# A change to a kernel

A Trainium2 kernel in raw Bass. Each change is traced through the code before it is run; then its result is given, and at the end why.

## The kernel

This version passes the check below. Parts that the changes do not touch are left out, as marked.

~~~python
from contextlib import ExitStack
import numpy as np
import concourse.bass as bass
from concourse import mybir
F32 = mybir.dt.float32
F32R = mybir.dt.float32r
I32 = mybir.dt.int32
U8 = mybir.dt.uint8
BF16 = mybir.dt.bfloat16
ALU = mybir.AluOpType
ACT = mybir.ActivationFunctionType
AX = mybir.AxisListType.X
P = 128
NB = 8
S = 512
NT = 4
D = 256
H = 16
DH = 64
NN = NB * NT
# ... lines 21 to 26 left out
E8, M = 8, 128
NS_E = 2 * NN + E8
CAP = NN * P
F = 512
NS_H = NN + E8 - 1
ROW = D + 2
class Dry:
# ... lines 34 to 38 left out
    def value_load(self, *a, **k):
        return 0
class Counts:
    def __init__(self, nc, ctx):
        self.nc, self.ctx = nc, ctx
        self.sem, self.value, self.real = {}, {}, False
        self.idle, self.over, self.count, self.landed = {True: [], False: []}, set(), {}, []
# ... lines 46 to 55 left out
    def did(self, name, *key):
        step = 16 if name[:2] in ("d_", "i_") else 1
        if not self.real:
            if name not in self.sem:
                self.begin(name)
            assert name not in self.over, name
            i = self.sem[name][0]
            self.count[i] += step
            assert key not in self.value[name], (name, key)
            self.value[name][key] = self.count[i]
        return self.sem[name][1], step
    def mark(self):
        self.landed.append([(name, *list(v)[-1]) for name, v in self.value.items() if name[:2] in ("d_", "i_")])
    def retire(self, last, kept=()):
        for name in list(self.sem):
            if name not in self.over and self.born[name] <= last and not name.startswith(kept):
                self.over.add(name)
                self.idle[name[:2] == "i_"].append(self.sem[name])
# ... lines 74 to 76 left out
    def wait_ge(self, *conds):
        if not self.c.real:
            return
        want = {}
        flat = list(conds)
        while flat:
            x = flat.pop(0)
            if isinstance(x, list):
                flat = x + flat
            elif x is not None:
                i, sem = self.c.sem[x[0]]
                v = self.c.value[x[0]][x[1:]]
                if v > max(self.seen.get(i, 0), want.get(i, (0, 0))[0]):
                    want[i] = (v, sem)
        for i, (v, sem) in want.items():
            self.e.wait_ge(sem, v)
            self.seen[i] = v
class Cell:
    def __init__(self, ap, *over):
        self.ap, self.over = ap, list(over)
class Use:
    def __init__(self, i, cell):
        self.i, self.ap, self.room = i, cell.ap, cell.over
class Ring:
    def __init__(self, cells):
        self.cells = [c if isinstance(c, Cell) else Cell(c) for c in cells]
        self.n, self.taken = 0, {}
    def take(self, key, *over):
        if key not in self.taken:
            i = self.n % len(self.cells)
            self.n += 1
            self.taken[key] = Use(i, self.cells[i])
            self.cells[i].over = list(over)
        return self.taken[key]
    def of(self, key):
        return self.taken[key] if key in self.taken else Use(0, self.cells[0])
# ... lines 113 to 117 left out
        at = (self.pos + 31) // 32 * 32
# ... lines 119 to 130 left out
def at(name, *key):
    return (name, *key)
# ... lines 133 to 194 left out
def head_steps(b):
# ... lines 196 to 198 left out
    for i in range(NT + 3):
        parts = []
        if i >= 3:
            parts.append((head_back(b, i - 3), 3))
        if i < NT:
            parts.append((head_front(b, i), 2))
        if 1 <= i <= NT:
            parts.append((head_middle(b, i - 1), 11))
# ... lines 207 to 217 left out
def order_one():
# ... lines 219 to 244 left out
    for m in range(last + 2):
        if m >= half and m - half < CLEARS:
            out.append(("clear", m - half))
        if m == FOLD_AT:
            out.append(("fold_value",))
        if m % half == 1 and m // half + 1 < NB:
            side.append([pre_steps(m // half + 1), 0.18, 0.0])
        if m >= half + 2 and (m - 2) % half == 0:
# ... lines 253 to 255 left out
            side.append(hd)
# ... lines 257 to 265 left out
def setup_one(k, nc, ins):
    k.split = (k.hi - 160000) // 32 * 32
    sb, top = Arena(nc, k.base, k.split), Arena(nc, k.split, k.hi)
# ... lines 269 to 280 left out
    k.bias = top("bias", [P, H, 1280])
# ... lines 282 to 316 left out
    k.ob.cells[0].over = [at("nvwo_mm", 0)]
# ... lines 318 to 321 left out
    for cell in k.prod.cells:
        cell.over = [at("wn1", 0), at("wn1", 1)]
    for step, *key in k.order1 + k.tail1:
        if step in ("hs", "hv"):
# ... lines 326 to 331 left out
    k.rS = Ring([k.ps[:, i, :] for i in (0, 1, 2, 3)])
    k.rM = Ring([k.ps[:, i, :] for i in (4, 7)])
    k.acc = [k.ps[:, i, :] for i in (5, 6)]
# ... lines 335 to 337 left out
def sync_one(k, sp, w):
    ins, did = k.ins, k.c.did
# ... lines 340 to 343 left out
    once("ident", cols(k.ident), ins["c_ident"])
# ... lines 345 to 353 left out
def sync_rest(k, sp):
    ins, did = k.ins, k.c.did
# ... lines 356 to 367 left out
    once("bq", cols(k.bq), row(ins["attn_bq"]))
# ... lines 369 to 373 left out
    once("bout", cols(k.bout), row(ins["attn_bout"]))
def sync_one_steps(k, sp, w, order):
    ins, did = k.ins, k.c.did
# ... lines 377 to 407 left out
def tensor_one(k, pe, w, order):
    did, ident = k.c.did, k.ident
    for step, *key in order:
        if step == "turn_x":
# ... lines 412 to 414 left out
            for t in range(NT):
                w.wait_ge(at("norm_x", b, t))
                i = pe.transpose(m.ap[:, t * P:(t + 1) * P], k.xin[:, t, c * P:(c + 1) * P], ident[:, :])
# ... lines 418 to 465 left out
                          start=False, stop=True, tile_position=(DH * j, 0)).then_inc(*did("S", b, p, t, j))
        elif step == "turn_p":
# ... lines 468 to 473 left out
            for j, (kt, t) in enumerate(LOTS[lot]):
                w.wait_ge(at("exp", b, h // 2, t, h % 2))
                i = pe.transpose(m.ap[:, j * P:(j + 1) * P], pb[:, SEG[t] + kt * P:SEG[t] + (kt + 1) * P], ident[:, :])
            i.then_inc(*did("T", b, h, lot))
        elif step == "turn_r":
# ... lines 479 to 481 left out
            for t in range(NT):
                i = pe.transpose(r.ap[:, t * P:(t + 1) * P], k.rcw.of((b, p)).ap[:, t, :], ident[:, :])
# ... lines 484 to 504 left out
        elif step == "pn_turn":
# ... lines 506 to 509 left out
            for j in range(2):
                i = pe.transpose(m.ap[0:2 * HB, j * P:(j + 1) * P], pn.ap[:, j, :, :].rearrange("p u h -> p (u h)"), ident[:, :])
# ... lines 512 to 522 left out
        elif step == "turn_h":
# ... lines 524 to 526 left out
            for t in range(NT):
                i = pe.transpose(m.ap[:, t * P:(t + 1) * P], k.hn[:, t, c * P:(c + 1) * P], ident[:, :])
# ... lines 529 to 548 left out
        elif step == "turn_o":
# ... lines 550 to 553 left out
            for c in range(2):
                i = pe.transpose(m.ap[:, c * P:(c + 1) * P], o.ap[:, c * P:(c + 1) * P], ident[:, :])
# ... lines 556 to 564 left out
def vector_one(k, dv, w, order):
    did = k.c.did
    rM, rS = k.rM, k.rS
    for step, *key in order:
# ... lines 569 to 607 left out
        elif step == "score":
# ... lines 609 to 614 left out
            for j in range(2):
                h = 2 * p + j
                w.wait_ge(at("S", b, p, t, j))
                dv.tensor_tensor_reduce(pb.ap[:, j, SEG[t]:SEG[t] + n], rS.of(("S", b, p, t, j)).ap[:, 0:n],
                                        k.bias[:, h, CAUSAL[t]:CAUSAL[t + 1]], -1.0, sn.ap[:, t, h:h + 1], ALU.add, ALU.min,
# ... lines 620 to 660 left out
        elif step in ("hs", "hv"):
# ... lines 662 to 694 left out
    did = k.c.did
# ... lines 696 to 731 left out
def load_bias(k, e, g):
    fv = k.ins["fside"].rearrange("h (t p) k -> t p h k", p=P)
    for t in range(NT):
        e.dma_start(k.bias[:, 2 * g:2 * g + 2, CAUSAL[t]:CAUSAL[t + 1]],
                    fv[t][:, 2 * g:2 * g + 2, 0:P * (t + 1)]).then_inc(*k.c.did(f"d_bias{g}", t))
def scalar_one(k, ac, w, order):
    did = k.c.did
    rM, rS = k.rM, k.rS
    for step, *key in order:
# ... lines 741 to 745 left out
        elif step == "norm_x":
            b, n = key[0], k.lnx[0]
            w.wait_ge(at("lnx_nm", b))
            for t in range(NT):
                ac.activation(k.xin[:, t, :], k.xin[:, t, :], ACT.Identity, bias=k.nmr[:, t:t + 1],
# ... lines 751 to 784 left out
        elif step == "soft":
# ... lines 786 to 788 left out
            for j in range(2):
                part = pb.ap[:, j, ALL[t][0]:ALL[t][1]]
                w.wait_ge(at("ttr", b, p, t, j))
                ac.activation(part, part, ACT.Exp, bias=ms[:, 0, j, t:t + 1], scale=-1.0,
# ... lines 793 to 814 left out
        elif step == "lat":
# ... lines 816 to 819 left out
            ac.activation(k.latT[0:DH, :], rM.of(("lat", b)).ap[0:DH, :], ACT.Identity, bias=k.bd[:, :]).then_inc(*did("latT", b))
# ... lines 821 to 838 left out
def gpsimd_one(k, po, w, order):
    did = k.c.did
    for step, *key in order:
        if step == "causal":
            g = key[0]
            w.wait_ge(at(f"d_bias{g}", NT - 1))
            for t in range(NT):
                d = k.bias[:, 2 * g:2 * g + 2, CAUSAL[t] + P * t:CAUSAL[t + 1]]
# ... lines 847 to 862 left out
        elif step in ("hs", "hv"):
# ... lines 864 to 885 left out
def order_tail():
# ... lines 887 to 901 left out
    for n, part in enumerate(two):
        out += part + chain[:1]
        chain = chain[1:]
        if n % 4 != 3:
            out.append(next(share))
# ... lines 907 to 920 left out
def setup_two(k, nc, ins):
    sb, low = Arena(nc, k.split, k.hi), Arena(nc, k.base + 17 * 1024, k.split)
# ... lines 923 to 930 left out
    k.before = sb("ew_before", [P, E8, E8])
# ... lines 932 to 967 left out
    k.bank = [Cell(k.ps[:, i, :]) for i in range(8)]
    k.rR, k.rL, k.rG = Ring([k.bank[0], k.bank[5], k.bank[6]]), Ring(k.bank[2:3]), Ring([k.bank[1], k.bank[3]])
    k.rC = Ring(k.bank[0:1])
    k.rU, k.rD = Ring([k.bank[5], k.bank[6]]), Ring(k.bank[0:1])
# ... lines 972 to 990 left out
def sync_two(k, sp, w, order):
    did, ins = k.c.did, k.ins
    def load(name, i, dst, src):
        sp.dma_start(dst, src).then_inc(*did("d_" + name, i))
    for step, *key in order:
        if step == "e_weights":
            load("router", 0, cols(k.wt), ins["moe_wt"].rearrange("(c p) e -> p c e", p=P))
            load("router", 1, cols(k.wg), ins["moe_wg"])
            load("router", 2, cols(k.cT), ins["condT"][:, 0:NB])
            load("router", 3, cols(k.before), ins["c_before"])
            for b in range(NB - 1):
                w.wait_ge([at(f"d_x1_{t % 2}", b, t) for t in range(NT)])
                load(f"ex1_{b}", 0, k.ex1[:, b * NT:(b + 1) * NT, :], k.x1d[b * NT:(b + 1) * NT].rearrange("t p d -> p t d"))
            load("shared", 0, cols(k.sg), ins["sh_gate"].rearrange("(c p) m -> p c m", p=P))
            load("shared", 1, cols(k.su), ins["sh_up"].rearrange("(c p) m -> p c m", p=P))
            load("shared", 2, cols(k.sd), ins["sh_down"].rearrange("(c p) m -> p c m", p=P))
            load("tables", 0, cols(k.upper), ins["c_upper"])
            load("tables", 1, cols(k.thr), ins["c_thr"][:, 0:2 * NN])
            load("tables", 2, cols(k.iota), ins["c_iota"][:, 0:NS_E])
            load("tables", 3, cols(k.place), ins["c_place"])
            load("ec2", 0, cols(k.ec2), row(ins["ln2_b"]))
        elif step == "mha_load":
            w.wait_ge(at("x1", NB - 1, NT - 1))
            load("mw", 0, cols(k.mwqk), ins["wi_qk"].rearrange("(c p) n -> p c n", p=P))
            load("mw", 7, cols(k.mwv), ins["wi_v"].rearrange("(c p) n -> p c n", p=P))
            load("mw", 1, cols(k.mbqk), ins["bi_qk"])
            load("mw", 2, cols(k.mbv), row(ins["bi"][2 * D:3 * D]))
            load("mw", 3, cols(k.mwo), ins["wo2"].rearrange("(c p) n -> p c n", p=P))
            load("mw", 4, cols(k.mbo), row(ins["bo2"]))
            load("mw", 5, cols(k.mg1), row(ins["ln1_g"]))
            load("mw", 6, cols(k.mb1), row(ins["ln1_b"]))
            w.wait_ge(at("d_yd0", 0))
            load("m_x0", 0, cols(k.mx), k.yd[0:NT].rearrange("t p d -> p t d"))
# ... lines 1024 to 1035 left out
        elif step == "keep":
            b = key[0]
            w.wait_ge(at("e_keep", b))
            load("x1c", b, k.x1c[b * NT:(b + 1) * NT].rearrange("t p d -> p t d"), k.ex1[:, b * NT:(b + 1) * NT, :])
# ... lines 1040 to 1045 left out
def tensor_two(k, pe, w, order):
    did, ident = k.c.did, k.ident
    for step, *key in order:
# ... lines 1049 to 1052 left out
        elif step == "r_turn":
            b = key[0]
            for c in range(2):
                m = route_ring(k, b).take(("turn", b, c), at("e_xT", b, c))
                w.wait_ge(at(f"d_ex1_{b}", 0) if b < NB - 1 else at("x1", b, NT - 1), m.room)
                for t in range(NT):
                    i = pe.transpose(m.ap[:, t * P:(t + 1) * P], k.ex1[:, b * NT + t, c * P:(c + 1) * P], ident[:, :])
# ... lines 1060 to 1067 left out
        elif step == "r_back":
# ... lines 1069 to 1075 left out
            for t in range(NT):
                n = b * NT + t - LOT[g][0]
                i = pe.transpose(m.ap[:, n * E8:(n + 1) * E8], l.ap[:, t * P:(t + 1) * P], ident[0:E8, 0:E8])
# ... lines 1079 to 1109 left out
        elif step == "mha_load":
            for i, cell in ((4, k.rM.cells[0]), (7, k.rM.cells[1])):
                k.bank[i].over = list(cell.over)
            k.rR.cells, k.rR.n = [k.bank[0], k.bank[4]], 0
            k.rD.cells, k.rD.n = [k.bank[7], k.bank[2]], 0
        elif step == "expert":
            j = key[0]
            if j < NS_E // 2:
# ... lines 1118 to 1122 left out
                for u in range(2):
                    for c in range(2):
                        i = pe.transpose(m.ap[:, (2 * u + c) * P:(2 * u + c + 1) * P], x.ap[:, u, c * P:(c + 1) * P], ident[:, :])
                i.then_inc(*did("e_sT_t", j))
            if 0 <= j - 1 < NS_E // 2:
                n = j - 1
                w.wait_ge(at("e_te1", 0))
                for u in range(2):
                    k.ereg[n, u] = pe.value_load(k.tei[0:1, 2 * n + u:2 * n + u + 1], min_val=0, max_val=E8 - 1)
                t, m = k.esT.of(n), k.rG.take(("e", n), at("e_ml", n))
                w.wait_ge(at("e_sT", n), at("d_gu", 2 * E8 - 1), m.room)
                for u in range(2):
                    for c in range(2):
                        i = pe.matmul(m.ap[:, u * D:(u + 1) * D], t.ap[:, u, c, :],
                                      k.gu[:, bass.ds(k.ereg[n, u], 1), c * D:(c + 1) * D].rearrange("p o f -> p (o f)"),
                                      start=(c == 0), stop=(c == 1))
                i.then_inc(*did("e_gu", n))
            if 0 <= j - 3 < NS_E // 2:
# ... lines 1141 to 1143 left out
                for u in range(2):
                    i = pe.matmul(m.ap[:, u * D:(u + 1) * D], a.ap[:, u, :],
                                  k.dn[:, bass.ds(k.ereg[n, u], 1), :].rearrange("p o f -> p (o f)"), start=True, stop=True)
                i.then_inc(*did("e_o", n))
            if 0 <= j - 2 < NS_E // 2:
# ... lines 1149 to 1151 left out
                for u in range(2):
                    i = pe.transpose(m.ap[:, u * P:(u + 1) * P], q.ap[:, 0, u, :], ident[:, :])
                i.then_inc(*did("e_aT_t", n))
def vector_two(k, dv, w, order):
    did = k.c.did
    for step, *key in order:
# ... lines 1158 to 1164 left out
        elif step in ("r_soft", "r_rank", "r_cnt", "r_oh"):
            route(k, dv, w, step, key[0])
        elif step == "gate":
# ... lines 1168 to 1170 left out
            col = lambda i: k.esm[:, i, n0:n1]
# ... lines 1172 to 1180 left out
            dv.tensor_tensor(col(3), gates[0], gates[1], ALU.add).then_inc(*did("gate_s", g, 0))
            w.wait_ge(at("gate_s", g, 0))
            dv.tensor_scalar(col(3), col(3), 1e-20, None, ALU.add).then_inc(*did("gate_s", g, 1))
            w.wait_ge(at("gate_s", g, 1))
            dv.reciprocal(col(2), col(3)).then_inc(*did("gate_s", g, 2))
            w.wait_ge(at("gate_s", g, 2))
            for u in range(2):
                dv.tensor_tensor(gates[u], gates[u], col(2), ALU.mult)
# ... lines 1189 to 1224 left out
def count(k, dv, w, g):
    did = k.c.did
# ... lines 1227 to 1239 left out
    inc, exc, row = c[a], c[1 - a], c[2]
# ... lines 1241 to 1255 left out
    dv.tensor_tensor(row[:, :, :], exc[:, :, :], wide8(k.place[:, 0:E8], n), ALU.add).then_inc(*did("c_row", g, 0))
    w.wait_ge(at("c_row", g, 0))
    dv.tensor_tensor(row[:, :, :], row[:, :, :], oh, ALU.mult).then_inc(*did("c_row", g, 1))
    w.wait_ge(at("c_row", g, 1))
    dv.tensor_reduce(k.spos[:, n0:n1, :].rearrange("p t u -> p (t u)"), row[:, :, :], AX, ALU.add).then_inc(*did("c_row", g, 2))
# ... lines 1261 to 1264 left out
    did = k.c.did
# ... lines 1266 to 1299 left out
def places(k, dv, w, g):
    did = k.c.did
    n0, n1 = LOT[g]
    n, row = 2 * (n1 - n0), k.cum[g][2]
    oh = k.oh[:, n0:n1, :, :].rearrange("p t u x -> p (t u) x")
    w.wait_ge(at("s_base", 0))
    dv.tensor_tensor(row[:, :, :], k.exc[g][:, :, :], wide8(k.tot[:, 3, :], n), ALU.add).then_inc(*did("p_row", g, 0))
    w.wait_ge(at("p_row", g, 0))
    dv.tensor_tensor(row[:, :, :], row[:, :, :], oh, ALU.mult).then_inc(*did("p_row", g, 1))
    w.wait_ge(at("p_row", g, 1))
    dv.tensor_reduce(k.spos[:, n0:n1, :].rearrange("p t u -> p (t u)"), row[:, :, :], AX, ALU.add).then_inc(*did("p_row", g, 2))
    w.wait_ge(at("p_row", g, 2))
    dv.tensor_copy(k.epos[:, :].rearrange("p (u t) -> p t u", u=2)[:, n0:n1, :], k.spos[:, n0:n1, :]).then_inc(*did("e_posi", g))
def route(k, dv, w, step, g):
    did = k.c.did
# ... lines 1315 to 1317 left out
    col = lambda i: k.esm[:, i, n0:n1]
    wide = lambda i: k.esm[:, i, n0:n1].unsqueeze(2).broadcast_to([P, GT, E8])
    c0, c1 = k.cmp[:, 0, 0:GT, :, :], k.cmp[:, 1, 0:GT, :, :]
    if step == "r_soft":
        w.wait_ge(at("e_lgc", g))
        dv.tensor_reduce(col(0), lv, AX, ALU.max).then_inc(*did("r_s", g, 0))
        w.wait_ge(at("r_s", g, 0))
        dv.tensor_tensor(lv, lv, wide(0), ALU.subtract).then_inc(*did("r_s", g, 1))
    elif step == "r_rank":
        w.wait_ge(at("r_exp", g))
        dv.tensor_reduce(col(1), lv, AX, ALU.add).then_inc(*did("r_r", g, 0))
        w.wait_ge(at("r_r", g, 0))
        dv.reciprocal(col(2), col(1)).then_inc(*did("r_r", g, 1))
# ... lines 1331 to 1351 left out
def scalar_two(k, ac, w, order):
    did = k.c.did
    for step, *key in order:
# ... lines 1355 to 1362 left out
        elif step == "r_score":
# ... lines 1364 to 1366 left out
            ac.activation(l.ap[:, :], route_ring(k, b).of(("score", b)).ap[0:E8, :], ACT.Identity, bias=k.cs[:, b:b + 1], scale=0.5).then_inc(*did("e_lgT", b))
# ... lines 1368 to 1402 left out
def gpsimd_two(k, po, w, order):
    did = k.c.did
    for step, *key in order:
        if step == "scatter":
            n = key[0]
            w.wait_ge(at("c_pos", lot(n // NT)), at("d_ze", CLEARS - 1), at(f"d_ex1_{n // NT}", 0) if n < NN - NT else at("x1", NB - 1, NT - 1))
            for u in range(2):
                po.indirect_dma_start(k.xed, bass.IndirectOffsetOnAxis(ap=k.sposi[:, n, u:u + 1], axis=0),
                                      k.ex1[:, n, :], None).then_inc(*did("i_sc", n, u))
        elif step == "expert":
            j = key[0]
            def fetch(n):
                x = k.exs.of(n)
                w.wait_ge(at("gix", 0), at("i_sc", NN - 1, 1), x.room)
                for u in range(2):
                    po.indirect_dma_start(x.ap[:, u, :], None, k.xed,
                                          bass.IndirectOffsetOnAxis(ap=k.gix[:, 2 * n + u:2 * n + u + 1], axis=0)).then_inc(*did(f"i_exs{n % 4}", n, u))
# ... lines 1420 to 1445 left out
def period(b):
# ... lines 1447 to 1456 left out
    for s in range(SLOTS):
# ... lines 1458 to 1460 left out
        if 0 <= b < NB and i < SLOTS * NB:
            out[s].append(("m_st", b, g, t, 1 - half))
        elif b == NB - 1 and half == 0:
            out[s] += [("m_st", b, g, t, 1), ("m_st", b, g, t, 0)]
        if 0 <= i < SLOTS * NB:
            out[s].append(("m_max",) + score(i))
        v = n - 3
        if v >= 0 and v % 2 == 0 and v // 32 < NB:
            out[s].append(("m_av", v // 32, v % 32 // 8, v % 8 // 2))
            if v % 8 == 6:
                out[s].append(("m_of", v // 32, v % 32 // 8))
        if s % 8 == 3 and 0 <= n - 11 < 32 * NB:
            out[s].append(("m_back", (n - 11) // 32, (n - 11) % 32 // 8))
        if s % 8 == 4 and 0 <= n + 4 < 32 * NB:
            out[s].append(("m_split", (n + 4) // 32, (n + 4) % 32 // 8))
# ... lines 1476 to 1485 stand in the diff
        out[3].append(("h_load", 0))
        out[17].append(("h_load", 1))
        for i in range(HLOT[0][1] // NT):
            for j, x in enumerate(("h_turn", "h_score", "h_back")):
                out[6 + 3 * i + j].append((x, i))
        out[25].append(("h_gate", 0))
        out[27].append(("h_count", 0))
    if b < 0:
        del out[:FIRST]
    if b == NB:
        del out[4:]
        out[2].append(("h_turn", NB - 2))
        out.append(last_rows(iter([("h_scatter", n) for n in range(*HLOT[0])])))
# ... lines 1499 to 1508 left out
    out += [("f_out", b, 1), ("h_gate", 1), ("f_norm", b, 0)] + some(1)
    out += [("f_out", b, 2), ("f_norm", b, 1)] + some(1) + [("f_out", b, 3), ("f_norm", b, 2), ("f_norm", b, 3)]
    return out + [("h_turn", b), ("h_count", 1)] + list(lots) + [("h_scatter", n) for n in range(*HLOT[1])]
def order_three():
    out = [("m_init",)] + [x for part in fetch_steps(0).values() for x in part]
    out += [("m_fill",), ("p_turn", 0, 0), ("p_turn", 0, 1), ("p_x", 1)]
    out += [("p_qk", 0, 0, 0), ("p_qk", 0, 0, 1), ("p_gather", 1, 0), ("p_qk", 0, 1, 0), ("p_qk", 0, 1, 1), ("p_gather", 1, 1)]
    out += [("p_v", 0, 0), ("p_v", 0, 1), ("m_banks",)] + period(-1)
    for b in range(NB + 1):
        out += period(b)
    out += [("h_score", NB - 1), ("h_back", NB - 1), ("h_gate", HLAST), ("h_count", HLAST)]
    return out + [("h_scatter", n) for n in range(*HLOT[HLAST])] + [("h_slots",)]
# ... lines 1521 to 1528 stand in the diff
    k.myg = Ring([sb(f"m_yg{i}", [P, D]) for i in range(4)])
    at_q = sb.pos
    sb.pos += 4 * S * 4
    ring = [[None] * 6 for _ in range(3)]
    at_cells = {}
    for pair in ((2, 3), (4, 5), (0, 1)):
        if pair == (4, 5):
            sb.pos += 2 * S * 4
        at_cells[pair] = sb.pos
        for cells, name in zip(ring, ("m_qa", "m_qb", "m_kb")):
            for i in pair:
                cells[i] = sb(f"{name}{i}", [P, S], F32R)
    k.qa, k.qb, k.kb = [Ring(cells) for cells in ring]
    at_v = sb.pos
    k.va = Ring([sb(f"m_va{i}", [P, NT, H, 32]) for i in range(2)])
    for i in range(2):
        k.va.cells[i].over = [at("m_va1", i)]
    k.mmx = Ring([sb(f"m_mx{i}", [P, NT, P]) for i in range(2)])
    for i in range(2):
        k.mmx.cells[i].over = [at("m_mx0", i)]
# ... lines 1549 to 1553 left out
    k.of = sb("m_of", [P, S])
# ... lines 1555 to 1560 left out
    k.qM, k.qS = Ring([k.ps[:, 6, :]]), Ring([k.ps[:, 0:2, :], k.ps[:, 2:4, :]])
    k.qE, k.qO = Ring([k.ps[:, 4:6, :]]), Ring([k.ps[:, 7, :]])
    k.qL = Ring(k.qS.cells[1:2])
    k.qP = Ring([k.ps[:, i, :] for i in (4, 5, 6, 7)])
    done = [at("m_exp", NB - 1, G4 - 1, NT - 1, j) for j in range(2)]
    k.qF = Ring([Cell(k.ps[:, 4, :], done), Cell(k.ps[:, 5, :], done), Cell(k.ps[:, 7, :], at("m_of", NB - 1, G4 - 1)), k.qM.cells[0]])
# ... lines 1567 to 1582 left out
def sync_three(k, sp, w, order):
    did, ins = k.c.did, k.ins
    for step, *key in order:
# ... lines 1586 to 1599 left out
            w.wait_ge(at(f"d_kh{kb.i}", b, g, 3))
            for j in range(4):
                sp.dma_start(bits(qa)[high[j], :], bits(qb)[low[j], :]).then_inc(*did(f"d_ql{qa.i}", b, g, j))
        elif step == "p_keep":
            b = key[0]
            w.wait_ge(at("m_ga", b, NT - 1, 1))
            sp.dma_start(k.yd[b * NT:(b + 1) * NT].rearrange("t p d -> p t d"), cols(k.mx)).then_inc(*did("d_myd", b))
        elif step == "f_load":
            b, t = key
            z = k.zb[t].of((b, t))
            w.wait_ge(z.room, at("d_myd", b))
            sp.dma_start(z.ap[:, :], k.yd[b * NT + t]).then_inc(*did(f"d_mz{t}", b, t))
        elif step == "f_norm" and key[0] < NB - 2:
# ... lines 1613 to 1626 stand in the diff
        if step == "p_turn":
            b, c = key
            m = prep_ring(k, "turn", b, c).take(("turn", b, c), at("m_yT", b, c))
            w.wait_ge(at("m_ga", b, NT - 1, 1), m.room)
            for t in range(NT):
                i = pe.transpose(one_bank(m.ap)[:, t * P:(t + 1) * P], k.mx[:, t, c * P:(c + 1) * P], ident[:, :])
            i.then_inc(*did("m_tr", b, c))
        elif step == "p_qk":
            b, g, h = key
            m = prep_ring(k, "qk", b, g).take(("qk", b, g, h), at("m_qkc", b, g, h))
            w.wait_ge(at("m_yT", b, 1), at("d_mw", 6), m.room)
            for c in range(2):
                i = pe.matmul(one_bank(m.ap)[:, 0:D], k.mwqk[:, c, g * P:(g + 1) * P], k.yT[:, c, h * D:(h + 1) * D],
# ... lines 1640 to 1651 left out
        elif step == "m_neg":
# ... lines 1653 to 1655 left out
            for t in range(NT):
                i = pe.transpose(one_bank(m.ap)[:, t * P:(t + 1) * P], x.ap[:, t, :], ident[:, :])
            i.then_inc(*did("m_mT", b, g))
        elif step == "m_st":
# ... lines 1660 to 1663 left out
            elif half:
                if len(k.qE.cells) == 1:
                    k.qE.cells.append(Cell(k.ps[:, 2:4, :], [at("m_max", b, G4 - 1, NT - 1, j) for j in range(2)]))
                scores(k, pe, w, [], [(b, g, kt, 1), (b, g, kt, 0)])
        elif step == "m_banks":
            k.qE.cells[0].over = k.qP.cells[0].over + k.qP.cells[1].over
            k.qM.cells[0].over = list(k.qP.cells[2].over)
            k.qO.cells[0].over = list(k.qP.cells[3].over)
# ... lines 1672 to 1682 left out
        elif step == "m_back":
# ... lines 1684 to 1686 left out
            for t in range(NT):
                i = pe.transpose(m.ap[:, t * P:(t + 1) * P], k.of[:, t * P:(t + 1) * P], ident[:, :])
            i.then_inc(*did("m_ofT", b, g))
        elif step == "f_turn":
# ... lines 1691 to 1693 left out
            for c in range(2):
                i = pe.transpose(m.ap[:, c * P:(c + 1) * P], ot.ap[:, t, 8 * c:8 * c + 8, :], ident[:, :])
# ... lines 1696 to 1704 left out
    did, last = k.c.did, {}
# ... lines 1706 to 1745 left out
    did = k.c.did
# ... lines 1747 to 1803 left out
def scalar_three(k, ac, w, order):
    did, ins = k.c.did, k.ins
    for step, *key in order:
# ... lines 1807 to 1815 left out
        elif step == "p_qk":
# ... lines 1817 to 1821 left out
            ac.activation(qa.ap[:, half], m, ACT.Identity, bias=k.mbq[:, g:g + 1], scale=k.mbqk[:, G4:G4 + 1]).then_inc(*did("m_qh", b, g, h))
            w.wait_ge(z.room)
            ac.activation(z.ap[:, half], m, ACT.Identity, bias=k.mbq[:, g:g + 1], scale=k.mbqk[:, G4:G4 + 1]).then_inc(*did("m_qkc", b, g, h))
# ... lines 1825 to 1845 left out
def gpsimd_three(k, po, w, order):
    did = k.c.did
    for step, *key in order:
        if step == "p_gather":
# ... lines 1850 to 1852 left out
            for u in range(2):
# ... lines 1854 to 1856 left out
                po.indirect_dma_start(y.ap[:, :], None, k.yed, bass.IndirectOffsetOnAxis(ap=k.epos[:, n:n + 1], axis=0)).then_inc(*did(f"i_mg{y.i}", b, t, u))
# ... lines 1858 to 1887 left out
            z = k.zb[t].of((b, t))
            w.wait_ge(at("m_xn", b, t))
            po.tensor_tensor(z.ap[:, :], z.ap[:, :], k.mg1[:, :], ALU.mult).then_inc(*did("m_lg", b, t))
            w.wait_ge(at("m_lg", b, t))
            if b >= NB - 2:
                w.wait_ge(scored(NB - 1, 1))
            out = z.ap[:, :] if b < NB - 2 else k.x2b[b][:, t, 0:D]
            po.tensor_tensor(out, z.ap[:, :], k.mb1[:, :], ALU.add).then_inc(*did("m_lb", b, t))
HLOT = ((0, NN - 2 * NT), (NN - 2 * NT, NN - NT), (NN - NT, NN))
HLAST = len(HLOT) - 1
HX, HZ, HG = 10, 6, 4
def hlot(b):
    return max(0, b - (NB - 3))
# ... lines 1901 to 1907 stand in the diff
    k.hsm = e["w"]("h_sm", [P, 13, NN, 4])
    k.hlg = e["mx"]("h_lg", [P, NN, 12])
    k.hlgT = Ring([e["x"](f"h_lgT{i}", [12, S]) for i in range(2)])
    k.cw = e["mx"]("h_cw", [P, NN, E8])
    k.hoh = e["mx"]("h_oh", [P, NN, E8])
    k.hcum = [[e["v0"](f"h_cum{g}{i}", [P, n1 - n0, E8]) for i in range(3)] for g, (n0, n1) in enumerate(HLOT)]
    k.hmore = e["v0"]("h_more", [P, E8, NN])
    k.hin = e["v0"]("h_in", [P, NS_H, E8])
    k.hin2 = e["q"]("h_in2", [P, NS_H, E8])
    k.htot = e["v0"]("h_tot", [P, HLAST + 4, E8])
    k.hte = e["v0"]("h_te", [P, 5, NS_H])
    k.hgix = e["v0"]("h_gix", [P, NS_H], I32)
    k.htei = e["v0"]("h_tei", [P, NS_H], I32)
    k.hspos = e["v0"]("h_spos", [P, NN])
    k.hsposi = e["v0"]("h_sposi", [P, NN], I32)
    k.wgx = e["end"]("hw_gx", [P, 2, 12])
    k.bgx = e["end"]("hw_bgx", [12, 1])
    k.hbefore = e["end"]("hw_before", [P, E8, E8])
    k.hupper = e["end"]("hw_upper", [P, P])
    k.hthr = e["end"]("hw_thr", [P, NN])
    k.hiota = e["end"]("hw_iota", [P, NS_H])
    k.hplace = e["end"]("hw_place", [P, E8 + 1])
    k.hones = e["end"]("h_ones", [P, P])
    k.b2 = sb("hw_b2", [P, E8 * D])
# ... lines 1932 to 1938 stand in the diff
    k.lnh = ln_tiles(sb, "h_ln", 3)
    free = score(SLOTS * (NB - 1) + LEAD - 2)
    bank = [Cell(k.ps[:, i, :], at("m_max", *free) if i < 2 else None) for i in range(8)]
# ... lines 1942 to 1948 stand in the diff
    def load(name, i, dst, src):
        sp.dma_start(dst, src).then_inc(*did("d_" + name, i))
    for step, *key in order:
        if step == "h_tables":
            load("gx", 0, k.wgx[:, :, 0:4], ins["w_group"].rearrange("(c p) g -> p c g", p=P))
            load("bg", 0, k.bgx[0:4, :], ins["b_group"].rearrange("(n o) -> n o", o=1))
            load("bx", 0, k.bgx[4:12, :], ins["b_expert"].rearrange("(n o) -> n o", o=1))
            for g in range(4):
                for c in range(2):
                    load("gx", 1 + 2 * g + c, k.wgx[:, c, 4 + 2 * g:6 + 2 * g], ins["w_expert"][g, c * P:(c + 1) * P, :])
            load("htab", 0, cols(k.hbefore), ins["c_before"])
            load("htab", 1, cols(k.hupper), ins["c_upper"])
            load("htab", 2, cols(k.hthr), ins["c_thr"][:, 0:NN])
            load("htab", 3, cols(k.hiota), ins["c_iota"][:, 0:NS_H])
            load("htab", 4, cols(k.hplace), ins["c_place"])
        elif step == "h_load":
            w.wait_ge(scored(NB - 1, 1) if key[0] else scored(NB - 2, G4 - 1))
            w.wait_ge(at("m_v", NB - 1, NT - 1), at("m_ga", NB - 1, NT - 1, 1))
            for b in (NB - 3,) if key[0] else range(NB - 3):
                w.wait_ge([at(f"d_x2_{t}", b, t) for t in range(NT)])
                load(f"hx2{b}", 0, k.x2b[b][:, :, 0:D], k.x2d[b * NT:(b + 1) * NT].rearrange("t p d -> p t d"))
# ... lines 1970 to 1975 stand in the diff
    did, ident = k.c.did, k.ident
    for step, *key in order:
        if step == "h_turn":
            b = key[0]
            for c in range(2):
                m = k.hA.take(("turn", b, c), at("h_xT", b, c))
                w.wait_ge(at(f"d_hx2{b}", 0) if b < NB - 2 else at("m_lb" if b < NB - 1 else "m_lv", b, NT - 1), m.room)
                for t in range(NT):
                    i = pe.transpose(m.ap[:, t * P:(t + 1) * P], k.x2b[b][:, t, c * P:(c + 1) * P], ident[:, :])
                i.then_inc(*did("h_tr", b, c))
        elif step == "h_score":
            b = key[0]
            m, xt = k.hA.take(("score", b), at("h_lgT", b)), k.hxT.of(b)
# ... lines 1989 to 1992 left out
        elif step == "h_back":
# ... lines 1994 to 2000 left out
            for t in range(NT):
                n = b * NT + t - HLOT[g][0]
                i = pe.transpose(m.ap[:, n * 12:(n + 1) * 12], l.ap[:, t * P:(t + 1) * P], ident[0:12, 0:12])
# ... lines 2004 to 2012 left out
        elif step == "h_expert":
            j = key[0]
            if j < NS_H:
                if j == 0:
                    for n in range(NS_H):
                        k.hxs.take(n, at("h_sT_t", n), at("h_z", n), at(f"i_hxg{n % HG}", n), at(f"i_out{n % HZ}", n))
                x, m = k.hxs.of(j), k.hX.take(("e", j), at("h_sT", j))
                w.wait_ge(at(f"i_hxs{j % HX}", j), m.room)
                for c in range(2):
                    i = pe.transpose(m.ap[:, c * P:(c + 1) * P], x.ap[:, c * P:(c + 1) * P], ident[:, :])
                i.then_inc(*did("h_sT_t", j))
            if 0 <= j - 1 < NS_H:
# ... lines 2025 to 2051 stand in the diff
        if step == "h_tables":
            dv.memset(k.hones[:, :], 1.0).then_inc(*did("h_ones", 0))
        elif step == "h_gate":
            gating(k, dv, w, key[0])
        elif step == "h_count":
            hcount(k, dv, w, key[0])
        elif step == "h_slots":
            hslots(k, dv, w)
        elif step == "h_expert":
            j = key[0]
            if 0 <= j - 1 < NS_H:
# ... lines 2063 to 2078 stand in the diff
                dv.tensor_tensor(z.ap[:, :], k.hD.of(("e", n)).ap[:, 0:D], k.b2[:, bass.ds(k.hreg_v[n] * D, D)], ALU.add).then_inc(*did("h_yb", n))
                w.wait_ge(at("h_yb", n), at(f"i_hxs{n % HX}", n))
                dv.scalar_tensor_tensor(z.ap[:, :], z.ap[:, :], x[:, D:D + 1], x[:, 0:D], ALU.mult, ALU.add).then_inc(*did("h_z", n))
                w.wait_ge(at("h_z", n))
                dv.bn_stats(l["st"][:, i, :], z.ap[:, :]).then_inc(*did("h_st", n))
                w.wait_ge(at("h_st", n))
                dv.bn_aggr(l["mv"][:, i, :], l["st"][:, i, :]).then_inc(*did("h_ag", n))
                w.wait_ge(at("h_ag", n), at("d_g2", 0))
                dv.tensor_scalar(l["ve"][:, i:i + 1], l["mv"][:, i:i + 1, 1], EPS, None, ALU.add).then_inc(*did("h_ve", n))
                dv.scalar_tensor_tensor(z.ap[:, :], z.ap[:, :], l["mv"][:, i, 0:1], k.g2[:, :], ALU.subtract, ALU.mult).then_inc(*did("h_cen", n))
def hcount(k, dv, w, g):
    did = k.c.did
    n0, n1 = HLOT[g]
# ... lines 2092 to 2133 left out
def hslots(k, dv, w):
    did = k.c.did
# ... lines 2136 to 2155 left out
    dv.tensor_tensor(k.hin[:, :, :], slot.unsqueeze(2).broadcast_to([P, NS_H, E8]), wide8(first, NS_H),
# ... lines 2157 to 2159 left out
    dv.tensor_tensor(k.hin2[:, :, :], k.hin[:, :, :], wide8(tot, NS_H), ALU.mult).then_inc(*did("hs_in2", 0))
    w.wait_ge(at("hs_te", 0))
    dv.tensor_tensor(k.hin[:, :, :], k.hin[:, :, :], wide8(first, NS_H), ALU.mult).then_inc(*did("hs_in", 1))
# ... lines 2163 to 2169 left out
    dv.tensor_copy(k.htei[:, :], te).then_inc(*did("h_tei", 0))
# ... lines 2171 to 2176 left out
def gating(k, dv, w, g):
    did = k.c.did
# ... lines 2179 to 2182 left out
    col = lambda i: s_[:, i, :, 0]
# ... lines 2184 to 2190 left out
    dv.tensor_reduce(col(0), gl, AX, ALU.max)
# ... lines 2192 to 2196 left out
    dv.tensor_reduce(col(2), gl, AX, ALU.add)
    dv.tensor_reduce(quad(3), xl, AX, ALU.add).then_inc(*did("hg_add", g))
    w.wait_ge(at("hg_add", g))
    dv.reciprocal(col(4), col(2))
# ... lines 2201 to 2205 left out
    dv.tensor_reduce(col(6), gl, AX, ALU.max).then_inc(*did("hg_top", g))
# ... lines 2207 to 2230 left out
def scalar_four(k, ac, w, order):
    did, ins = k.c.did, k.ins
    for step, *key in order:
# ... lines 2234 to 2237 left out
            for c in range(2):
                w.wait_ge(at("h_tr", b, c), xt.room)
                ac.activation(xt.ap[c][:, :], k.hA.of(("turn", b, c)).ap, ACT.Copy).then_inc(*did("h_xT", b, c))
        elif step == "h_score":
            b = key[0]
            l = k.hlgT.take(b, at("h_lgb", b))
            w.wait_ge(at("h_lg", b), at("d_myd", NB - 1), at("m_tr", NB - 1, 1), l.room)
            ac.activation(l.ap[:, :], k.hA.of(("score", b)).ap[0:12, :], ACT.Identity, bias=k.bgx[:, 0:1]).then_inc(*did("h_lgT", b))
        elif step == "h_gate":
            g = key[0]
            l = k.hlg[:, HLOT[g][0]:HLOT[g][1], :]
            w.wait_ge(at("hg_sub", g))
            ac.activation(l, l, ACT.Exp).then_inc(*did("hg_exp", g))
# ... lines 2251 to 2264 stand in the diff
        if step == "h_scatter":
            n = key[0]
            w.wait_ge(at("h_gs", n // NT), at("h_id", n // NT), at("hc_pos", hlot(n // NT)))
            po.indirect_dma_start(k.xhd, bass.IndirectOffsetOnAxis(ap=k.hsposi[:, n:n + 1], axis=0), k.x2b[n // NT][:, n % NT, :],
                                  None).then_inc(*did("i_hsc", n))
        elif step == "h_expert":
            j = key[0]
            def fetch(n):
                x = k.hxs.of(n)
                w.wait_ge(at("hgix", 0), at("i_hsc", NN - 1), x.room)
                po.indirect_dma_start(x.ap[:, :], None, k.xhd, bass.IndirectOffsetOnAxis(ap=k.hgix[:, n:n + 1], axis=0)).then_inc(*did(f"i_hxs{n % HX}", n))
# ... lines 2276 to 2296 stand in the diff
ONE = frozenset("x_last turn_h lat q2 kv2 hs hs_soft hs_sum hv hv_end turn_o x1".split())
class Kernel:
    def __init__(self, nc, ctx, ins, out):
        self.nc, self.ins, self.out = nc, ins, out
        self.c = Counts(nc, ctx)
        self.fence = ctx.enter_context(nc.semaphore("fence"))
        self.ps = ctx.enter_context(nc.psum_tensor("ps", [P, 8, 512], F32))
        self.x1d = nc.dram_tensor("x1_scratch", [NN, P, D], F32).ap()
        self.x2d = nc.dram_tensor("x2_scratch", [NN, P, D], F32).ap()
        self.x1c = nc.dram_tensor("x1c_scratch", [NN, P, D], F32).ap()
        self.xhd = nc.dram_tensor("xh_scratch", [E8 * CAP, ROW], F32).ap()
        self.xed = nc.dram_tensor("xe_scratch", [E8 * CAP, D], F32).ap()
        self.lo, self.hi = nc.sbuf_base, nc.sbuf_usable_end
        sb = Arena(nc, self.lo, self.hi)
        self.ident = sb("ident", [P, P])
# ... lines 2312 to 2315 left out
        self.ereg, self.hreg, self.hreg_v = {}, {}, {}
# ... lines 2317 to 2320 left out
def row(v):
    return v.rearrange("(o n) -> o n", o=1).broadcast_to([P, v.shape[0]])
# ... lines 2323 to 2423 left out
    before = np.tril(np.ones((8, 8), np.float32), -1)
# ... lines 2425 to 2433 left out
def side_by_side(q, key):
    both = np.stack([v.reshape(*v.shape[:-1], H, 16) for v in (q, key)], -2)
    return np.ascontiguousarray(both.reshape(*q.shape[:-1], 2 * D))
def layout(inputs):
    a = {k: np.ascontiguousarray(v) for k, v in inputs.items()}
    col = lambda v, n: np.ascontiguousarray(v.reshape(n, P).T)
# ... lines 2440 to 2442 left out
    t = {
        "x": a["x"], "fside": a["fside_16xSxS_0"], "cond": a["cond_64"], "mask": a["mask_BxS_bk0"].view(np.int32),
        "g_in": col(a["L0_cond_g_in"], 2), "g_out": col(a["L0_cond_g_out"], 2),
        "null_bias": a["L0_cond_null_attn_bias"], "cond_wq": a["L0_cond_Wq"], "cond_wkv": a["L0_cond_Wkv"],
        "cond_wo": a["L0_cond_Wo"],
        "attn_wq": a["L0_attn_Wq"], "attn_bq": a["L0_attn_bq"], "attn_wdown": a["L0_attn_Wdown"],
        "attn_bdown": a["L0_attn_bdown"], "attn_wup": a["L0_attn_Wup"], "attn_bup": a["L0_attn_bup"],
        "attn_wout": a["L0_attn_Wout"], "attn_bout": a["L0_attn_bout"],
        "condT": np.ascontiguousarray(a["cond_64"].T),
        "moe_wt": np.ascontiguousarray(a["L0_cond2_wt"].T), "moe_wg": np.ascontiguousarray(a["L0_cond2_wg"].T),
        "moe_gate": a["L0_cond2_w_gate"], "moe_up": a["L0_cond2_w_up"], "moe_down": a["L0_cond2_w_down"],
        "sh_gate": a["L0_cond2_sw_gate"], "sh_up": a["L0_cond2_sw_up"], "sh_down": a["L0_cond2_sw_down"],
        "wi_qk": side_by_side(wi[0:D].T, wi[D:2 * D].T), "wi_v": np.ascontiguousarray(wi[2 * D:3 * D].T), "bi": bi,
        "bi_qk": np.ascontiguousarray(np.concatenate([side_by_side(bi[0:D], bi[D:2 * D]).reshape(NT, P).T, rows], 1)),
        "wo2": np.ascontiguousarray(a["L0_ffn_out_proj_w"].T), "bo2": a["L0_ffn_out_proj_b"],
# ... lines 2458 to 2464 stand in the diff
def kernel(**inputs):
    import concourse.bacc as bacc
    from concourse.bass_utils import run_bass_kernel_spmd
    arrays = layout({k: np.asarray(v) for k, v in inputs.items()})
    nc = bacc.Bacc("TRN2", target_bir_lowering=False, num_devices=1, dynamic_dma_scratch_size=4096)
    ins = {k: nc.dram_tensor("in_" + k, v.shape, mybir.dt.from_np(v.dtype), kind="ExternalInput").ap()
           for k, v in arrays.items()}
    out = nc.dram_tensor("out_y", (NB, S, D), F32, kind="ExternalOutput").ap()
    build(nc, ins, out)
    r = run_bass_kernel_spmd(nc, [{"in_" + k: v for k, v in arrays.items()}], core_ids=[0])
    return r.results[0]["out_y"]
~~~

## The check

Each version is built for the chip and then run in the instruction-level simulator with its race detector on. The run must end, and the outputs must be finite and agree with the reference within bounds. A version can fail by a data race, a semaphore race, a deadlock, NaN or inf, wrong values, a read of memory that it has not written, or a refusal by the build. The simulator fills memory that was never written with NaN and refuses most reads of bytes that still belong to an earlier tile. The race detector takes semaphore waits and drains, with what follows from them, as order. Queue order serves between TensorE's matmuls and transposes, except in the row-tile case below; on another engine it does not order a compute instruction's write after an earlier compute instruction's read, whatever the distance. It also counts as data races, when nothing orders them, two engines on one PSUM bank and 32-partition quadrant, reads included; two matmuls from different row tiles of one tiling mode into one bank and quadrant; and two Pool instructions in which different Q7 cores both read or both write the same 16 partitions, the cores being counted from each operand's start partition. A wait on an engine's compute instruction covers its earlier compute instructions. Most reads of SBUF or PSUM bytes last written under another tensor's name are refused, padding included.

## Change 1, to the kernel above

~~~diff
--- before.py
+++ after.py
@@ -1476,10 +1476,10 @@
         if s % 8 == 5 and 0 <= n + 3 < 32 * NB:
             out[s].append(("m_neg", (n + 3) // 32, (n + 3) % 32 // 8))
         out[s] += more[s]
-    load = [x for e in range(E8) for x in (("g_w1", e), ("g_w2", e))] + [("g_b1",)]
+    load = [("g_w2", e) for e in range(E8)] + [("g_b1",)]
     for i, x in enumerate(load):
-        if i // 4 == b - 1:
-            out[4 + 8 * (i % 4)].append(x)
+        if i // 2 == b - 1:
+            out[4 + 16 * (i % 2)].append(x)
     if b == NB - 2:
         out[30].append(("h_tables",))
     if b == NB - 1:
@@ -1521,8 +1521,8 @@
 def setup_three(k, nc, ins):
     sb = Arena(nc, k.end2, k.hi)
     k.order3 = order_three()
-    k.w1, k.w2 = sb("hw_w1", [P, E8, 2 * F]), sb("hw_w2", [P, E8, 4 * D])
-    k.b1 = sb("hw_b1", [P, E8 * F])
+    k.w2 = sb("hw_w2", [P, E8, 4 * D])
+    k.b1 = sb("hw_b1", [P, E8 * 4])
     k.mbq = sb("m_bq", [P, G4])
     at_y = (sb.pos + 31) // 32 * 32
     k.yT = sb("m_yT", [P, 2, S])
@@ -1613,14 +1613,11 @@
             b, t = key
             w.wait_ge(at("m_lb", b, t))
             sp.dma_start(k.x2d[b * NT + t], k.zb[t].of((b, t)).ap[:, :]).then_inc(*did(f"d_x2_{t}", b, t))
-        elif step == "g_w1":
-            x = key[0]
-            sp.dma_start(k.w1[:, x, :].rearrange("p (c f) -> p c f", c=2), ins["w1"][x].rearrange("(c p) f -> p c f", p=P)).then_inc(*did("d_hw", x, 0))
         elif step == "g_w2":
             x = key[0]
             sp.dma_start(k.w2[:, x, :].rearrange("p (c d) -> p c d", c=4), ins["w2"][x].rearrange("(c p) d -> p c d", p=P)).then_inc(*did("d_hw", x, 1))
         elif step == "g_b1":
-            sp.dma_start(k.b1[:, :], row(ins["b1"].rearrange("x f -> (x f)"))).then_inc(*did("d_hw", E8, 0))
+            sp.dma_start(k.b1[:, :], ins["b1"]).then_inc(*did("d_hw", E8, 0))
 def tensor_three(k, pe, w, order):
     did, ident = k.c.did, k.ident
     for step, *key in order:
@@ -1901,7 +1898,7 @@
 def count_ring(k, g):
     return k.hX if g == 1 else k.hA
 def order_four():
-    return [("h_more",)] + [("h_expert", j) for j in range(NS_H + 5)] + [("h_end",)]
+    return [("h_more",)] + [("h_expert", j) for j in range(NS_H + 4)] + [("h_end",)]
 def setup_four(k, nc, ins):
     k.order4 = order_four()
     e, sb = k.early, Spaces(*k.spare)
@@ -1932,7 +1929,7 @@
     k.g2 = sb("hw_g2", [P, D])
     k.hsT = Ring([sb(f"h_sT{i}", [P, 2, P]) for i in range(3)])
     k.hxs = Ring([sb(f"h_xs{i}", [P, ROW]) for i in range(HX)])
-    k.hhb = Ring([sb(f"h_hb{i}", [P, F]) for i in range(2)])
+    k.w1 = Ring([sb(f"hw_w1{i}", [P, 2, F]) for i in range(3)])
     k.hhT = Ring([sb(f"h_hT{i}", [P, 4, P]) for i in range(2)])
     k.hz = Ring([sb(f"h_z{i}", [P, D]) for i in range(HZ)])
     k.hxg = Ring([sb(f"h_xg{i}", [P, D]) for i in range(HG)])
@@ -1942,7 +1939,7 @@
     for i in (2, 3):
         bank[i].over = [at("m_exp", NB - 1, G4 - 1, NT - 1, j) for j in range(2)]
     k.hA, k.hB = Ring(bank[0:1]), Ring(bank[1:2])
-    k.hX, k.hH, k.hT4, k.hD = [Ring(bank[i:i + 2]) for i in (0, 2, 4, 6)]
+    k.hX, k.hH, k.hD = Ring(bank[0:2]), Ring(bank[2:6]), Ring(bank[6:8])
     k.exch, k.inch = [None] * len(HLOT), [None] * len(HLOT)
 def sync_four(k, sp, w, order):
     did, ins = k.c.did, k.ins
@@ -1970,6 +1967,14 @@
         elif step == "h_more":
             load("b2", 0, cols(k.b2), row(ins["b2"].rearrange("x d -> (x d)")))
             load("g2", 0, cols(k.g2), row(ins["ln2_g"]))
+        elif step == "h_expert":
+            j = key[0]
+            for n in range(3) if j == 0 else [j + 2]:
+                if n < NS_H:
+                    t = k.w1.take(n, at("h_h", n, 3))
+                    w.wait_ge(at("h_tei", 0), t.room)
+                    r = sp.value_load(k.htei[0:1, n:n + 1], min_val=0, max_val=E8 - 1)
+                    sp.dma_start(t.ap[:, :, :], ins["w1"][bass.ds(r, 1)].rearrange("o (c p) f -> p (o c) f", p=P)).then_inc(*did(f"d_w1{n % 3}", n))
         elif step == "h_end":
             w.wait_ge([at(f"i_out{n % HZ}", n) for n in range(NS_H - HZ, NS_H)])
 def tensor_four(k, pe, w, order):
@@ -2025,27 +2030,22 @@
                 n = j - 1
                 w.wait_ge(at("h_tei", 0))
                 k.hreg[n] = pe.value_load(k.htei[0:1, n:n + 1], min_val=0, max_val=E8 - 1)
-                t, m = k.hsT.of(n), k.hH.take(("e", n), at("h_hb", n))
-                w.wait_ge(at("h_sT", n), at("d_hw", E8, 0), m.room)
-                for c in range(2):
-                    i = pe.matmul(m.ap, t.ap[:, c, :], k.w1[:, bass.ds(k.hreg[n], 1), c * F:(c + 1) * F].rearrange("p o f -> p (o f)"),
-                                  start=(c == 0), stop=(c == 1))
-                i.then_inc(*did("h_h", n))
-            if 0 <= j - 3 < NS_H:
-                n = j - 3
+                t, m = k.hsT.of(n), k.hH.take(("e", n), at("h_relu", n, 3))
+                w.wait_ge(at("h_sT", n), at(f"d_w1{n % 3}", n), m.room)
+                for f in range(4):
+                    for c in range(2):
+                        i = pe.matmul(m.ap[:, f * P:(f + 1) * P],
+                                      k.w1.of(n).ap[:, c, f * P:(f + 1) * P],
+                                      t.ap[:, c, :], start=(c == 0), stop=(c == 1))
+                    i.then_inc(*did("h_h", n, f))
+            if 0 <= j - 2 < NS_H:
+                n = j - 2
                 t, m = k.hhT.of(n), k.hD.take(("e", n), at("h_yb", n))
-                w.wait_ge(at("h_relu", n), m.room)
+                w.wait_ge(at("h_relu", n, 3), at("d_hw", E8 - 1, 1), m.room)
                 for f in range(4):
                     i = pe.matmul(m.ap[:, 0:D], t.ap[:, f, :], k.w2[:, bass.ds(k.hreg[n], 1), f * D:(f + 1) * D].rearrange("p o f -> p (o f)"),
                                   start=(f == 0), stop=(f == 3))
                 i.then_inc(*did("h_o", n))
-            if 0 <= j - 2 < NS_H:
-                n = j - 2
-                q, m = k.hhb.of(n), k.hT4.take(("e", n), at("h_relu", n))
-                w.wait_ge(at("h_hb", n), m.room)
-                for f in range(4):
-                    i = pe.transpose(m.ap[:, f * P:(f + 1) * P], q.ap[:, f * P:(f + 1) * P], ident[:, :])
-                i.then_inc(*did("h_hT_t", n))
 def vector_four(k, dv, w, order):
     did = k.c.did
     for step, *key in order:
@@ -2063,16 +2063,13 @@
                 n = j - 1
                 w.wait_ge(at("h_tei", 0))
                 k.hreg_v[n] = dv.value_load(k.htei[0:1, n:n + 1], min_val=0, max_val=E8 - 1)
-                q = k.hhb.take(n, at("h_hT_t", n))
-                w.wait_ge(at("h_h", n), at("d_hw", E8, 0), q.room)
-                dv.tensor_tensor(q.ap[:, :], k.hH.of(("e", n)).ap, k.b1[:, bass.ds(k.hreg_v[n] * F, F)], ALU.add).then_inc(*did("h_hb", n))
-            if 0 <= j - 4 < NS_H:
-                n = j - 4
+            if 0 <= j - 3 < NS_H:
+                n = j - 3
                 z, l = k.hz.of(n), k.lnh[n // 2 % 3]
                 w.wait_ge(at("h_cen", n), at("h_rs", n), at(f"i_hxg{n % HG}", n))
                 dv.scalar_tensor_tensor(z.ap[:, :], z.ap[:, :], l["rs"][:, n % 2:n % 2 + 1], k.hxg.of(n).ap[:, :], ALU.mult, ALU.add).then_inc(*did("h_res", n))
-            if 0 <= j - 3 < NS_H:
-                n = j - 3
+            if 0 <= j - 2 < NS_H:
+                n = j - 2
                 i, l, x = n % 2, k.lnh[n // 2 % 3], k.hxs.of(n).ap
                 z = k.hz.take(n, at(f"i_out{n % HZ}", n))
                 w.wait_ge(at("h_o", n), at("d_b2", 0), z.room)
@@ -2251,14 +2248,17 @@
         elif step == "h_expert":
             j = key[0]
             if j < NS_H:
-                t = k.hsT.take(j, at("h_h", j))
+                t = k.hsT.take(j, at("h_h", j, 3))
                 w.wait_ge(at("h_sT_t", j), t.room)
                 ac.activation(t.ap[:, :, :], k.hX.of(("e", j)).ap[:, 0:D].rearrange("p (c k) -> p c k", c=2), ACT.Copy).then_inc(*did("h_sT", j))
-            if 0 <= j - 2 < NS_H:
-                n = j - 2
-                t = k.hhT.take(n, at("h_o", n))
-                w.wait_ge(at("h_hT_t", n), t.room)
-                ac.activation(t.ap[:, :, :], k.hT4.of(("e", n)).ap.rearrange("p (f k) -> p f k", f=4), ACT.Relu).then_inc(*did("h_relu", n))
+            if 0 <= j - 1 < NS_H:
+                n = j - 1
+                w.wait_ge(at("h_tei", 0))
+                r = ac.value_load(k.htei[0:1, n:n + 1], min_val=0, max_val=E8 - 1)
+                t, m = k.hhT.take(n, at("h_o", n)), k.hH.of(("e", n))
+                for f in range(4):
+                    w.wait_ge(at("h_h", n, f), at("d_hw", E8, 0), t.room)
+                    ac.activation(t.ap[:, f, :], m.ap[:, f * P:(f + 1) * P], ACT.Relu, bias=k.b1[:, bass.ds(r * 4 + f, 1)]).then_inc(*did("h_relu", n, f))
 def gpsimd_four(k, po, w, order):
     did = k.c.did
     for step, *key in order:
@@ -2276,21 +2276,21 @@
             if j == 0:
                 for n in range(3):
                     fetch(n)
-            if 0 <= j - 5 < NS_H:
-                n = j - 5
+            if 0 <= j - 4 < NS_H:
+                n = j - 4
                 w.wait_ge(at("h_res", n), at(f"i_out{(n - 1) % HZ}", n - 1) if n else None)
                 po.indirect_dma_start(k.out.rearrange("b s d -> (b s) d"), bass.IndirectOffsetOnAxis(ap=k.hxs.of(n).ap[:, D + 1:D + 2].bitcast(I32), axis=0),
                                       k.hz.of(n).ap[:, :], None).then_inc(*did(f"i_out{n % HZ}", n))
             if j + 3 < NS_H:
                 fetch(j + 3)
-            if 0 <= j - 1 < NS_H:
-                n = j - 1
+            if j < NS_H:
+                n = j
                 x, r = k.hxs.of(n), k.hxg.take(n, at("h_res", n))
                 w.wait_ge(at(f"i_hxs{n % HX}", n), r.room)
                 po.indirect_dma_start(r.ap[:, :], None, k.x1c.rearrange("t p d -> (t p) d"),
                                       bass.IndirectOffsetOnAxis(ap=x.ap[:, D + 1:D + 2].bitcast(I32), axis=0)).then_inc(*did(f"i_hxg{n % HG}", n))
-            if 0 <= j - 3 < NS_H:
-                n = j - 3
+            if 0 <= j - 2 < NS_H:
+                n = j - 2
                 i, l = n % 2, k.lnh[n // 2 % 3]
                 w.wait_ge(at("h_ve", n), at("mhalf", 0))
                 po.tensor_tensor(l["rs"][:, i:i + 1], l["ve"][:, i:i + 1], k.mhalf[:, 0:1], ALU.pow).then_inc(*did("h_rs", n))
@@ -2458,7 +2458,7 @@
         "ln1_g": a["L0_ffn_ln1_g"], "ln1_b": a["L0_ffn_ln1_b"], "ln2_g": a["L0_ffn_ln2_g"], "ln2_b": a["L0_ffn_ln2_b"],
         "w_group": a["L0_ffn_w_group"], "b_group": a["L0_ffn_b_group"],
         "w_expert": a["L0_ffn_w_expert"], "b_expert": a["L0_ffn_b_expert"].reshape(8),
-        "w1": a["L0_ffn_w1"], "b1": a["L0_ffn_b1"], "w2": a["L0_ffn_w2"], "b2": a["L0_ffn_b2"],
+        "w1": a["L0_ffn_w1"], "b1": col(a["L0_ffn_b1"].reshape(-1), E8 * 4), "w2": a["L0_ffn_w2"], "b2": a["L0_ffn_b2"],
     }
     t.update(constants())
     return t
~~~

### Trace

1. The hunks, in order.
- `period`: the load list loses `g_w1`; 9 entries, two per period.
- `setup_three`: `k.w1` is removed, `k.b1` shrinks to [P, 32].
- `sync_three`: the `g_w1` DMA is removed; `g_b1` is a plain copy; both remaining loads stay on `d_hw`.
- `order_four`: `NS_H + 4` expert steps instead of `NS_H + 5`.
- `setup_four`: ring `k.hhb` is replaced by ring `k.w1`, 3 cells of [P, 2, 512].
- Banks: `hH` takes banks 2 to 5, `hT4` is removed, `hD` keeps 6 and 7.
- `sync_four`: new `sp.value_load` and DMA into `k.w1`, semaphores `d_w10` to `d_w12`.
- `tensor_four`: 8 matmuls into four 128-column slices of one `hH` bank, `h_h` keyed (n, f); the transposes are removed; the second matmul moves to j-2.
- `vector_four`: the bias add is removed; stages move to j-3 and j-2.
- `scalar_four`: `ac.value_load`, four Relu activations with a bias from `k.b1`, `h_relu` keyed (n, f).
- `gpsimd_four`: stages move one step earlier.
- `layout`: `b1` becomes `col(..., 32)`.

2. Load schedule. Entries 0 to 7 are `g_w2`, entry 8 is `g_b1`. `i // 2 == b - 1` puts entries 0 and 1 in b=1 at slots 4 and 20, entries 6 and 7 in b=4, entry 8 in b=5 at slot 4. All nine are issued. The old indices reached 28, so 20 is in range.

3. `d_hw` waits. The counts are 16 per load: (7, 1) is 128 and (8, 0) is 144, if the semaphore starts at 0. The scalar queue waits `at("d_hw", E8, 0)`, the full total. TensorE now waits `at("d_hw", E8 - 1, 1)`, a partial count on a semaphore that nine DMAs share. Can increments of `g_b1` fill the 128? The Trainium skill, DMA: Bandwidth & Descriptors, warns that two DMAs in flight on one semaphore can meet a partial wait early. In the same `wait_ge`, TensorE also waits `at("h_relu", n, 3)`, and that activation follows the scalar wait for the full total, so the data is ordered anyway. Whether the detector still objects to the wait value is left open here; the phase fence (`mark`, `landed`, `fence`) may order it too, and the lines that use it are left out. A possible semaphore race stays open.

4. New `k.w1` ring. NS_H = 32 + 8 - 1 = 39. At j=0 n = 0, 1, 2 take cells 0, 1, 2; at j=1 n=3 takes cell 0 with room `at("h_h", 0, 3)`; at j=36 n=38 takes cell 2 with room `h_h(35, 3)`. The semaphore index `n % 3` equals the cell, and DMA n+3 is issued only after the matmuls that waited for DMA n, so each semaphore has one DMA in flight. TensorE at j=1 needs `d_w10(0)`, issued at j=0 with no room; there is no cycle. `h_tei` orders the register load. The source rearranges to [128, 2, 512], matching the cell. Space grows by 12288 - 4096 = 8192 bytes in `Spaces(*k.spare)`; the size of `k.spare` is left out, and the shrink in `setup_three` moves the other tiles down by about 48 KiB. The total cannot be formed.

5. First matmul, values. `matmul(m[:, f*P:(f+1)*P], w1[:, c, f*P:(f+1)*P], t[:, c, :])` gives hidden unit f*128+p on partition p and tokens along the free dimension, which is the layout that the old transposes produced for `hhT`. `col(v, 32)` gives `b1[p, x*4+f] = b1[x*512 + f*128 + p]`, matching `r * 4 + f`. Each group f has `start` at c=0 and ends at c=1 before the next begins; the next `start` clears bits but keeps data, so earlier slices survive. The arithmetic agrees with the old path.

6. PSUM bank of `hH`, trip n=0 (j=1). `k.hH.take(("e", 0), ...)` gives bank 2, all 512 columns, all four quadrants. TensorE writes columns 0-127 and increments `h_h` by 1, then does the same for 128-255, 256-383 and 384-511, with no wait inside the `for f` loop. The scalar queue runs `w.wait_ge(at("h_h", n, f), at("d_hw", E8, 0), t.room)` and then reads `m.ap[:, f * P:(f + 1) * P]`. For f=0 the wait covers only the first of these four increments. Is the activation on columns 0-127 ordered against the matmuls for f=1, 2, 3 in the same bank? TensorE waits for no `h_relu` between groups; its only `h_relu` waits are `m.room` (trip n-4) and the second matmul (after all groups). The scalar queue's earlier waits in this step are `h_sT_t(1)`, a transpose issued before these matmuls, `hsT` room (empty at j=1), `h_tei`, and `hhT` room (empty at n=0). None covers `h_h(0, 3)`. For a middle trip, n=20 in bank 2, the rooms are `h_h(18, 3)` for `hsT` at j=21 and `h_o(18)`; `h_o(18)` was issued at j=20, before the matmuls of n=20 at j=21. The last trip n=38 is the same. The Trainium skill, PSUM — Partial Sum Buffer, states that a TensorE write and a ScalarE read on one bank and quadrant collide even at disjoint columns, and the check counts that pair as a data race. The reads for f=0, 1, 2 are unordered against later matmuls on every trip.

7. Banks 4 and 5 joining `hH`. They have `over` None, as in the old `hT4`. First use is n=2 at j=3, after `h_tei` and the scatters of the last lot; whether that orders the last `qF` readers rests on lines left out.

8. Removed blocks and their waits. The transposes took `h_hb` and the `hT4` room; the vector add took `h_h`, `d_hw` and the `hhb` room. The keys `h_hb` and `h_hT_t` have no remaining user in the diff. `hH` room is now `h_relu(n, 3)`, which covers the three earlier activations. `hhT` is written after `h_o(n-2)` and read after `h_relu(n, 3)`. `k.hreg_v[n]` is loaded at j=n+1 and used at j=n+2.

9. Shifted stages and deadlock. GpSimd at j: scatter n=j-4 waits `h_res(j-4)`, made by the vector queue at step j-1, which needs `h_rs(j-4)` (GpSimd step j-2) and `i_hxg(j-4)` (step j-4). The `hxg` room for n=j is `h_res(j-4)`, already met. `fetch(j+3)` needs `i_out(j-7)`, issued at step j-3. The last step j=42 scatters n=38, so `h_end` finds all its keys. No cycle appears.

10. Operand legality. A register-offset bias pointer on the activation and a register-offset DRAM source on the SP queue are new forms, with 39 `value_load` calls added on each of the two engines. The Trainium skill does not say whether the builder accepts them; a refusal is possible but is not shown by printed lines.

11. Weighing. The bank conflict of step 6 is certain on every schedule and arises at n=0, the first expert tile. A build refusal (steps 4, 10) would come earlier but rests on unseen lines. The partial `d_hw` wait of step 3 is first executed at j=2, after the n=0 matmuls. The forecast is a data race between ScalarE's read of slice f=0 and TensorE's writes of slices 1 to 3 in bank 2.

Verdict before the run: it fails with a data race (chance of passing: 4 in 100).

### Result

The version failed with a data race.

~~~text
PsumBankConflict: PSUM bank conflict (core 0): Activation READ(ps) and the earlier PE WRITE(ps) both use PSUM bank 2, partitions 0-31, and nothing orders them: the earlier instruction is PE instruction #8489 and engine Activation is only synchronized with PE instructions through #8483.
Prior Instruction I-13606 :  PE Matmult out=[dt.float32@ps_set+1408:[[4096, 128], [1, 128]]] in=[dt.float32@h_sT0_312_set+128:[[256, 128], [1, 128]], dt.float32@hw_w10_325_set+896:[[1024, 128], [1, 128]]] start_tensor_calc=False stop_tensor_calc=True tile_size=(128, 128) tile_position=(0, 0)  update:S[s101]++1
Current Instruction I-27278 : ACT Activation out=[dt.float32@h_hT0_328_set:[[512, 128], [1, 128]]] in=[dt.float32@ps_set+1024:[[4096, 128], [1, 128]], dt.float32@hw_b1_216_set:R[Activation_tmp_27276][[32, 128], [1, 1]], 1, 0] func=ActivationFunctionType.Relu  update:S[s14]++1
~~~

## Trying a fix

Step 6 found it. PE #8489 writes `ps_set+1408`, slice f=3 of bank 2. The Activation reads `ps_set+1024`, slice f=0, after waiting only through #8483. Every Relu must wait for `h_h(n, 3)`. TensorE's partial `d_hw` wait, from step 3, gets the full count too.

~~~diff
--- before.py
+++ after.py
@@ -2042,5 +2042,5 @@
                 n = j - 2
                 t, m = k.hhT.of(n), k.hD.take(("e", n), at("h_yb", n))
-                w.wait_ge(at("h_relu", n, 3), at("d_hw", E8 - 1, 1), m.room)
+                w.wait_ge(at("h_relu", n, 3), at("d_hw", E8, 0), m.room)
                 for f in range(4):
                     i = pe.matmul(m.ap[:, 0:D], t.ap[:, f, :], k.w2[:, bass.ds(k.hreg[n], 1), f * D:(f + 1) * D].rearrange("p o f -> p (o f)"),
@@ -2258,5 +2258,5 @@
                 t, m = k.hhT.take(n, at("h_o", n)), k.hH.of(("e", n))
                 for f in range(4):
-                    w.wait_ge(at("h_h", n, f), at("d_hw", E8, 0), t.room)
+                    w.wait_ge(at("h_h", n, 3), at("d_hw", E8, 0), t.room)
                     ac.activation(t.ap[:, f, :], m.ap[:, f * P:(f + 1) * P], ACT.Relu, bias=k.b1[:, bass.ds(r * 4 + f, 1)]).then_inc(*did("h_relu", n, f))
 def gpsimd_four(k, po, w, order):
~~~

All four Relus now follow the bank's last matmul, and the next writer of that bank, four tiles later, waits for `h_relu(n, 3)`. TensorE never needs Relu n before finishing its eight matmuls, so no cycle arises. The `d_hw` wait becomes the full total. Tiles and space stay the same. The remaining risk is a fault that the early stop hid, likely in reused spare memory. Chance of passing: 85 in 100.

The patched version passed the check.

The run confirms that one total order per `hH` bank passes; the patched version was not run on a chip. The patch cures the fault but gives up the overlap of early Relus with later matmuls. "Every Relu must wait for `h_h(n, 3)`" is too strong: slices in separate banks would also do. No run tested the `d_hw` hunk alone, so its need is not proven.

## Why change 1 failed

The rule, from the check and from the Trainium skill, PSUM — Partial Sum Buffer, is that two engines on one bank and quadrant must be ordered, even at disjoint columns. The earlier kernel was protected by one increment, `did("h_h", n)`, after the last matmul into the bank. A chip would be harmed when the accesses overlap: that page reports `PSUM_COLLISION` and wrong read data (not run).

The trace in hindsight. Step 6 decided it and holds. Steps 3, 4, 7 and 10 rested on left-out lines or unknown builder behaviour. The first run reached the simulator, so the space of `k.w1` (step 4) and the register-offset operands (step 10) were accepted by the build. The patched version waits for the full `d_hw` count on TensorE, so its pass does not settle whether the detector would object to the partial wait of step 3. It leaves the `over` of banks 4 and 5 as it was, so the doubt of step 7 raised no report. These passes settle nothing about a chip.

To carry over. When one PSUM bank is cut into column slices with a semaphore increment per slice, check whether the reader of an early slice is ordered against the matmuls that still write later slices. Either the wait covers the last write into that bank and quadrant, or the later matmuls wait for the read, or the slices lie in different banks or quadrants.
